# A change to a kernel

A Trainium2 kernel in raw Bass. Each change is traced through the code before it is run; then its result is given, and at the end why.

## The inputs

From the reference program:

~~~python
kernel_name = 'mk_recurrent_d2_jaxref_r8_f5b4fe'
~~~

The reference program's inputs, by name, type and shape:

~~~text
L0_attn_hidden_states: float32 [8, 256, 256]
L0_attn_Wq: float32 [3072, 256]
L0_attn_Wk: float32 [3072, 256]
L0_attn_Wv: float32 [2048, 256]
L0_attn_Wo: float32 [256, 2048]
L0_ffn_wq_gate: int32 [704, 256]
L0_ffn_s_gate: float32 [704]
L0_ffn_wq_up: int32 [704, 256]
L0_ffn_s_up: float32 [704]
L0_ffn_wq_down: int32 [256, 704]
L0_ffn_s_down: float32 [256]
L1_attn_w_qkv: float32 [768, 256]
L1_attn_q_norm_w: float32 [16]
L1_attn_k_norm_w: float32 [16]
L1_attn_w_proj: float32 [256, 256]
L1_attn_b_proj: float32 [256]
L1_ffn_router_w: float32 [8, 256]
L1_ffn_gate_w: float32 [8, 256, 176]
L1_ffn_up_w: float32 [8, 256, 176]
L1_ffn_down_w: float32 [8, 176, 256]
L1_ffn_s_gate_w: float32 [256, 352]
L1_ffn_s_gate_b: float32 [352]
L1_ffn_s_up_w: float32 [256, 352]
L1_ffn_s_up_b: float32 [352]
L1_ffn_s_down_w: float32 [352, 256]
L1_ffn_s_down_b: float32 [256]
~~~

## The kernel

This version passes the check below. Parts that the changes do not touch are left out, as marked.

~~~python
from contextlib import ExitStack
import math
import concourse.bass as bass
from concourse import mybir
F32 = mybir.dt.float32
F32R = mybir.dt.float32r
I32 = mybir.dt.int32
ALU = mybir.AluOpType
ACT = mybir.ActivationFunctionType
AX = mybir.AxisListType
P = 128
D = 256
KC = D // P
NTOK, SEQ, BATCH = 2048, 256, 8
NT = NTOK // P
STEP = 512
NSTEP = NTOK // STEP
# ... lines 18 to 23 left out
HT = 6
# ... lines 25 to 29 left out
MT = 14
ME = E * I1 // P
# ... lines 32 to 35 left out
NSH = MT - ME
# ... lines 37 to 45 left out
def product(pe, out, lhs, rhs, first, last):
    (lh, ll), (rh, rl) = lhs, rhs
    pe.matmul(out, lh, rh, start=first, stop=False)
# ... lines 49 to 68 left out
class Shared:
    def __init__(self, nc, ctx):
# ... lines 71 to 77 left out
        self.bias, self.half_bias = n.sb("bias", [P, NSH, 2]), n.sb("half_bias", [P, NSH])
# ... lines 79 to 114 left out
def stage_first(nc, a, sh, s0, xn_dram, g_dram, wgu_dram, wd_dram, w1_dram, wp_dram):
    wg_in, wu_in, wd_in, scale_in, scale_rest_in, sd_in = (a[k] for k in ("wg", "wu", "wd", "scale", "scale_rest", "sd"))
    STEPS = (2, 3, 0, 1)
    L = HT * NSTEP
# ... lines 119 to 123 left out
    for i in range(len(PIECES)):
        PIECE_AT.setdefault(min(3 + i * 20 // len(PIECES), L - 2), []).append(i)
# ... lines 126 to 128 left out
    with ExitStack() as ctx:
# ... lines 130 to 149 left out
        S = {s: n.sem(s) for s in ("ones_set", "table_set", "id_in", "own", "consts", "ve_ready", "rs_ready", "xn_ready", "turned", "xs_hi", "xs_lo",
                                   "scale_in", "sd_in", "padded", "w_hi", "w_lo", "d_hi", "d_lo", "nqk_raw", "up_full", "act_ready",
                                   "prod", "hid_hi", "hid_lo", "down_done", "y_ready", "y_act", "y_out",
                                   "const_in", "piece_hi", "piece_lo", "rw_hi", "const_done")}
# ... lines 154 to 170 left out
        with nc.Block() as block:
            @block.sync
            def _(sp):
# ... lines 174 to 218 left out
                for K in range(3, L):
# ... lines 220 to 242 left out
            def _(pool):
# ... lines 244 to 251 left out
                for K in range(L):
# ... lines 253 to 266 left out
            def _(act):
# ... lines 268 to 296 left out
                for K in range(L):
# ... lines 298 to 325 left out
            def _(dve):
# ... lines 327 to 390 left out
                for K in range(L):
# ... lines 392 to 419 left out
            def _(pe):
# ... lines 421 to 463 left out
                for K in range(L):
# ... lines 465 to 470 left out
                down(L - 2)
                down(L - 1)
                keep_busy(pe, G[1], ones[:, 0:P], ones[:, :], 18)
def stage_attention0(nc, a, sh, s0, l1, xn_dram, g_dram, w1_dram, wp_dram, wgu_dram):
# ... lines 475 to 484 left out
    def slot_jobs(st, u):
        own = st if u < 5 else st + 1
        before = [(FIRST[u], own)] if 0 <= own < NST else []
        after = []
        if u in turns(st) and st + 1 < NST:
            after = [("r" + "kq"[turns(st).index(u)] + str(half), st + 1) for half in range(2)]
# ... lines 491 to 522 left out
    with ExitStack() as ctx:
# ... lines 524 to 544 left out
        S = {s: n_.sem(s) for s in (
            "w_hi", "w_lo", "job_full", "job_free", "job_hi", "rot_add", "rot_hi", "rot_lo", "score_full",
            "max_ready", "exp_ready", "sum_inv", "norm_ready", "turn_full", "turn_hi", "turn_free", "pv_done", "out_hi",
            "out_free", "zeroed", "own", "half_ready", "gated", "merged")}
# ... lines 549 to 559 left out
        with nc.Block() as block:
            @block.sync
            def _(sp):
# ... lines 563 to 569 left out
                def load_chunks(first, count):
                    for i in range(max(first, 0), min(first + count, len(CHUNK_SLOT))):
# ... lines 572 to 694 left out
            def _(act):
# ... lines 696 to 720 left out
                for st, u in SLOTS:
                    n = UN * st + u
                    first, second = slot_jobs(st, u)
# ... lines 724 to 727 left out
                    for job in first:
# ... lines 729 to 743 left out
            def _(dve):
                dve.memset(sk[DR:P, 1, :, :].bitcast(F32), 0.0).then_inc(S["zeroed"], 1)
                def job_out(job):
                    name, d = job
                    bank, i = PJ[JOB[job] % NJ], int(name[-1])
                    if name[0] == "r":
                        q = name[1]
                        half = int(name[2])
                        if half == 0 and d >= 1:
# ... lines 753 to 755 left out
                        for s in range(2):
                            m = dve.tensor_tensor(rot[q][:, 2 * half + s, :].rearrange("p (b n) -> p b n", b=2),
                                                  bank[:, :].rearrange("p (b n) -> p b n", b=2),
                                                  tab[:, 2 * "qk".index(q) + (s if half == 0 else 1 - s), :].unsqueeze(1)
# ... lines 760 to 803 left out
                for st, u in SLOTS:
                    n = UN * st + u
                    first, second = slot_jobs(st, u)
# ... lines 807 to 821 left out
                    for job in first:
# ... lines 823 to 841 left out
            def _(pe):
# ... lines 843 to 864 left out
                        if name == "rk0" and d >= 2:
                            pe.wait_ge(x_in[d % 2], 16 * (d // 2))
                        if name[0] == "r":
                            wcol = W_R + 512 * "kq".index(name[1]) + 256 * int(name[2])
                        else:
                            wcol = w_nope(name)
                        for c in range(KC):
                            m = product(pe, bank[:, :], w2(wcol + c * P, wcol + (c + 1) * P), x2(d, c, 0, STEP), c == 0, c == KC - 1)
                    m.then_inc(S["job_full"], 1)
                def scores(n):
                    d, h, bb = n // UN, n % UN // 2, n % 2
                    if n >= 2:
                        pe.wait_ge(S["exp_ready"], n - 1)
                    if n == 0:
                        pe.wait_ge(S["zeroed"], 1)
                    if bb == 0:
                        pe.wait_ge(S["job_free"], max(JOB[f"q{h}", d], JOB[f"k{h}", d]) + 1)
                        pe.wait_ge(kstack_in[h], KDMA * (d + 1))
                        pe.wait_ge(qstack_in[h], QDMA * (d + 1))
                    for t in range(2):
                        out = PS[n % 2][:, t * SEQ:(t + 1) * SEQ]
                        a, z = bb * SEQ + t * P, bb * SEQ
                        product(pe, out, (qn[:, h % 2, 0, a:a + P], qn[:, h % 2, 1, a:a + P]),
                                (kn[:, h % 2, 0, z:z + SEQ], kn[:, h % 2, 1, z:z + SEQ]), True, False)
                        pe.matmul(out, sq[:, h, a:a + P], sk[:, 0, h, z:z + SEQ], start=False, stop=False)
                        i = pe.matmul(out, sq[:, h, a:a + P], sk[:, 1, h, z:z + SEQ], start=False, stop=True)
                    i.then_inc(S["score_full"], 1)
                def turn(n):
                    pe.wait_ge(S["norm_ready"], n + 1)
                    if n >= 1:
                        pe.wait_ge(S["turn_free"], n)
                    for kc in range(2):
                        for t in range(2):
                            i = pe.transpose(PT[:, kc * SEQ + t * P:kc * SEQ + (t + 1) * P], pr[:, n % 2, t, kc * P:(kc + 1) * P],
                                             ident[:, :])
                    i.then_inc(S["turn_full"], 1)
                def values(n):
                    d, h, bb = n // UN, n % UN // 2, n % 2
                    pe.wait_ge(S["turn_free"], n + 1)
                    if bb == 0:
                        if n >= 2:
                            pe.wait_ge(S["out_free"], n // 2)
                        pe.wait_ge(S["job_free"], JOB["v3", d] + 1)
                    for kc in range(2):
                        vv = [v[:, d % 2, s, 2 * bb + kc, h * DV:(h + 1) * DV] for s in range(2)]
                        pp = [pt[:, n % 2, s, kc * SEQ:(kc + 1) * SEQ] for s in range(2)]
                        i = product(pe, PO[:, bb * SEQ:(bb + 1) * SEQ], vv, pp, kc == 0, kc == 1)
                    i.then_inc(S["pv_done"], 1)
                def rest(bank, count):
                    keep_busy(pe, bank, sh.wh[:, W_O:W_O + P], sh.wh[:, W_O:W_O + 512], count)
                for st, u in SLOTS:
                    n = UN * st + u
                    first, second = slot_jobs(st, u)
                    if n == -1:
                        rest(PO, 8)
                    if 0 <= n + 1 < N:
                        scores(n + 1)
                    for job in first:
                        do_job(job)
                    if n == N - 1:
                        pe.wait_ge(S["exp_ready"], N - 1)
                        rest(PS[(N - 2) % 2], 7)
                    if 0 <= n < N:
                        turn(n)
                    if n == -2:
                        rest(PO, 8)
                    if n == N + 1:
                        rest(PS[(N - 2) % 2], 5)
                    for job in second:
                        do_job(job)
                    if 0 <= n - 1 < N:
                        values(n - 1)
                rest(PS[(N - 2) % 2], 9)
def stage_layer1(nc, sh, l1, wgu_dram, wd_dram, ct_dram, qs_dram, ks_dram, out):
    N = BATCH * H1
    L = MT * NSTEP
    NJ, NPS, NSTK, NGU, ND, NCB, NHID = 3, 1, 4, 3, 3, 3, 3
    PER_LOAD = 2
    SLOTS = range(-H1, N + 5)
    T, Q, V, S_, P_, LOG, CMB, GU, DH = 4, 12, 12, 4, 12, 20, 4, 12, 6
# ... lines 945 to 951 stand in the diff
        if b + 1 < BATCH and u in (0, 1, 5):
# ... lines 953 to 961 stand in the diff
        if r in (0, 7 if s == 0 else 5) and 0 <= s < NSTEP:
            jobs.append(("L" if r == 0 else "C", s))
        return jobs
    def cost(job):
        return COST[job[0]] if job[0] in COST else S_
    PIECES = [x for K in range(L + 2) for x in (("g", K), ("G", K), ("D0", K - 2), ("u", K), ("U", K), ("D1", K - 2))
              if x[1] >= 0 and not (K >= L and x[1] == K)]
    ITEMS, left, credit = {}, list(PIECES), 0.0
    for n in SLOTS:
        ITEMS[n] = attn_jobs(n)
        if n >= -12:
            credit += (SLOT_GOAL - UNIT if n >= 0 else EARLY_GOAL) - sum(cost(j) for j in ITEMS[n])
            if left and left[0][0] in "GU":
                credit -= cost(left[0])
                ITEMS[n] = [left.pop(0)] + ITEMS[n]
            while left and (credit >= cost(left[0]) / 2 or n == SLOTS[-1]):
                credit -= cost(left[0])
                ITEMS[n] = ITEMS[n] + [left.pop(0)]
        ITEMS[n].sort(key=lambda item: item in (("X0", 0), ("X1", 0)))
    for s in range(NSTEP):
        items = ITEMS[2 * H1 * s - 12]
        first = items.index(("L", s))
        behind = [i for i, x in enumerate(items) if i > first and x[0][0] not in "Dgu"]
        last = behind[2] if len(behind) > 2 else len(items)
        items[first:last] = [("l", s)] + items[first + 1:last] + [("L", s)]
    AT = {item: n for n in SLOTS for item in ITEMS[n]}
    ORDER = [("T", 0)] + [item for n in SLOTS for item in ITEMS[n] if item[0][0] not in "Dgul"]
    JOB = {item: i for i, item in enumerate(ORDER)}
    LOAD_AT = {2 * PER_LOAD * i - (4 if i else 5): i for i in range(N // (2 * PER_LOAD))}
    U_AT = {n: [K for K in range(L) if AT["U", K] == n] for n in SLOTS}
    HID_AT = {n: [K for K in range(L) if AT["U", K] + 1 == n] for n in SLOTS}
    SUM_AT = {AT["D1", MT * (s + 1) - 1] + 1: s for s in range(NSTEP)}
    MERGE_AT = {max(n + 2, 2 * H1 * (s + 1) + 6) + 2 * i: (s, i) for n, s in SUM_AT.items() for i in range(4)}
    def halves(n):
        k = (len(ITEMS[n]) + 1) // 2
        return ITEMS[n][:k], ITEMS[n][k:]
    def step_of(K):
        return divmod(K, MT)
    def is_shared(K):
        return K % MT < NSH
    def routed_before(K):
        s, k = step_of(K)
        return s * ME + max(k - NSH, 0)
    def shared_before(K):
        s, k = step_of(K)
        return s * NSH + min(k, NSH)
    def experts(t):
        first, last = t * P // I1, (t * P + P - 1) // I1
        return [(e, max(e * I1 - t * P, 0), min((e + 1) * I1 - t * P, P)) for e in range(first, last + 1)]
    CB_COUNT, at = [], [0] * NCB
    for j in range(ME * NSTEP):
        at[j % NCB] += 16 * len(experts(j % ME))
        CB_COUNT.append(at[j % NCB])
    with ExitStack() as ctx:
        n_ = Names(nc, ctx, "l1_")
        x1, ident, w, wp, pt, wgu, xt = sh.x1, sh.ident, l1.w, l1.wp, l1.pt, l1.wgu, l1.xt
        s1 = n_.sb("s1", [P, 2, TT, D])
        xs = n_.sb("xs", [P, 2, 2, KC, STEP], F32R)
        qk, sqr = n_.sb("qk", [P, 2, TB, D]), n_.sb("sqr", [P, 2, TB, D])
        ss, rq, tq, three_halves = (n_.sb(s, [P, 4 * H1]) for s in ("ss", "rq", "tq", "three_halves"))
        tqk = n_.sb("tqk", [P, 2, 2, 2, SEQ], F32R)
        zq, sk = n_.sb("zq", [P, 2, NSTK, SEQ], F32R), n_.sb("sk", [P, NSTK, SEQ], F32R, shift=OFF)
        vc = n_.sb("vc", [P, 2, TB, H1, D1], F32R)
        vp = n_.sb("vp", [P, TB, VG, VBLK], F32R, shift=OFF)
        pr = n_.sb("pr", [P, 3, 2, SEQ])
        ot = n_.sb("ot", [P, 2, VG, SEQ], F32R, shift=OFF)
        nb, sm, ri = (n_.sb(s, [P, 3, 2]) for s in ("nb", "sm", "ri"))
        gt, ga = n_.sb("gt", [P, 2, STEP]), n_.sb("ga", [P, 2, STEP])
        gz = n_.sb("gz", [P, STEP])
        hid = n_.sb("hid", [P, NHID, 2, STEP], F32R, shift=OFF)
        wd = n_.sb("wd", [P, ND, 2, D], F32R)
        cb = n_.sb("cb", [P, NCB, STEP])
        lg, eq, oh, oh2 = (n_.sb(s, [P, TT, E]) for s in ("lg", "eq", "oh", "oh2"))
        m1 = n_.sb("m1", [P, TT])
        ct = n_.sb("ct", [E, STEP])
        y, yt = n_.sb("y", [P, 2, 2 * D]), n_.sb("yt", [P, 2, 2 * D])
        PJ = [n_.ps(f"job{i}") for i in range(NJ)]
        PS = [n_.ps(f"score{i}") for i in range(NPS)]
        PT = n_.ps("turn")
        PO = n_.ps("out")
        Y = [n_.ps(f"down{i}") for i in range(2)]
        job_free = [n_.sem(f"job_free{i}") for i in range(NJ)]
        gu_in = l1.gu_in
        zq_in, sk_in = ([n_.sem(f"{s}_in{i}") for i in range(NSTK // PER_LOAD)] for s in ("zq", "sk"))
        tqk_out = [n_.sem(f"tqk_out{i}") for i in range(2)]
        d_in, cb_in = ([n_.sem(f"{s}_in{i}") for i in range(3)] for s in ("d", "cb"))
        ct_stored = [n_.sem(f"ct_stored{i}") for i in range(2)]
        S = {s: n_.sem(s) for s in (
            "own", "consts", "zeroed", "vp_zeroed", "job_full", "xs_hi", "v_hi", "spread",
            "sq_ready", "ms_ready", "newton", "q_scaled", "k_scaled", "turned_hi",
            "score_full", "max_ready", "exp_ready", "sum_inv", "norm_ready", "turn_full", "turn_hi", "turn_free",
            "pv_done", "out_hi", "out_free", "tanh_ready", "gate_done", "cmul", "hid_hi", "hid_lo", "down_done",
            "lg_exp", "cm_ready", "y_ready", "y_tanh", "y_act", "gated", "merged", "last_merged", "stored")}
        def wait_free(engine, item):
            i = JOB[item]
            engine.wait_ge(job_free[i % NJ], i // NJ + 1)
        def wait_full(engine, item):
            engine.wait_ge(S["job_full"], JOB[item] + 1)
        def by_head(sums, r, q):
            return sums[:, 2 * H1 * r:2 * H1 * (r + 1)].rearrange("p (g q) -> p g q", q=q)
        def stack_of(i):
            return i % (NSTK // PER_LOAD)
        def bank_of(item):
            return PJ[JOB[item] % NJ] if item in JOB else None
        def free_of(item):
            return job_free[JOB[item] % NJ]
        def tokens(m, t):
            at = (m % 2) * SEQ + t * P
            return slice(at, at + P)
        def wait_merged(engine, s):
            engine.wait_ge(S["merged"], 2 * s + 2)
        with nc.Block() as block:
            @block.sync
            def _(sp):
                def load_gu(K):
                    if K >= NGU:
                        sp.wait_ge(S["job_full"], JOB["U", K - NGU] + 1)
                    sp.dma_start(wgu[:, K % NGU].bitcast(F32), wgu_dram[K % MT]).then_inc(gu_in[K % NGU], 16)
                def load_d(K):
# ... lines 1081 to 1091 stand in the diff
                    j = routed_before(K)
                    if j >= NCB:
                        sp.wait_ge(S["cmul"], j - NCB + 1)
                    for e, lo, hi in experts(k - NSH):
                        sp.dma_start(cb[lo:hi, j % NCB, :], ct_dram[s % 2, e:e + 1, :].broadcast_to([hi - lo, STEP]))\
# ... lines 1097 to 1111 stand in the diff
                    for h in range(2):
                        own = qs_dram[m % 2, half, h, j:j + PER_LOAD].rearrange("p d c n -> (d c) p n")
                        for base in (64 * h, 64 * h + 32):
                            sp.dma_start(zq[base:base + 32, h, at, :].bitcast(F32), own)                               .then_inc(zq_in[stack_of(i)], 16)
                    own = ks_dram[m % 2, half, :, :, :, j:j + PER_LOAD].rearrange("h c d p n -> (h c d) (p n)")
                    sp.dma_start(sk[:, at, :].bitcast(F32).rearrange("r p n -> r (p n)"),
                                  own.unsqueeze(1).broadcast_to([4 * D1, 2, PER_LOAD * SEQ])).then_inc(sk_in[stack_of(i)], 16)
                def transfers(n):
                    m, u = n // H1 + 1, n % H1
                    if m < BATCH and u - 1 in X_AT(m):
                        store_stack(m, X_AT(m).index(u - 1))
                    if n in LOAD_AT:
                        load_stack(LOAD_AT[n])
                def store(s):
                    for i in range(2):
                        if (s, i) == (NSTEP - 1, 1):
                            sp.wait_ge(S["last_merged"], 1)
                        else:
                            sp.wait_ge(S["merged"], 2 * s + i + 1)
                        sp.dma_start(out[s, i * 2 * P:(i + 1) * 2 * P].rearrange("(t p) d -> p t d", p=P),
                                     x1[:, s * TT + 2 * i:s * TT + 2 * i + 2, :]).then_inc(S["stored"], 16)
                due = [SLOTS[0]]
                def stack_until(n):
                    while due[0] <= n:
# ... lines 1136 to 1154 stand in the diff
                        store((K - 26) // MT)
                stack_until(SLOTS[-1])
                store(NSTEP - 1)
                sp.wait_ge(S["stored"], 32 * NSTEP)
            @block.gpsimd
            def _(pool):
                def pow_x(m):
                    pool.wait_ge(l1.ve_ready, m + 1)
                    pool.tensor_tensor(l1.rs[:, :], l1.ve[:, :], l1.mhalf[:, :], ALU.pow).then_inc(l1.rs_ready, 1)
                def root_rms(m, i):
                    if i == 0:
                        pool.wait_ge(S["ms_ready"], 2 * m + 2)
                    k = m * 12 + 4 * i
                    pool.tensor_tensor(tq[:, :], rq[:, :], rq[:, :], ALU.mult).then_inc(S["newton"], 1)
                    pool.wait_ge(S["newton"], k + 1)
                    pool.tensor_tensor(tq[:, :], tq[:, :], ss[:, :], ALU.mult).then_inc(S["newton"], 1)
                    pool.wait_ge(S["newton"], k + 2)
                    pool.tensor_tensor(tq[:, :], three_halves[:, :], tq[:, :], ALU.subtract).then_inc(S["newton"], 1)
                    pool.wait_ge(S["newton"], k + 3)
                    pool.tensor_tensor(rq[:, :], rq[:, :], tq[:, :], ALU.mult).then_inc(S["newton"], 1)
                    if i < 2:
                        pool.wait_ge(S["newton"], k + 4)
                def spread(m, a):
                    if a == 0:
                        wait_free(pool, ("V", m))
                        pool.wait_ge(S["v_hi"], m + 1)
                    if m == 0 and a == 0:
                        pool.wait_ge(S["vp_zeroed"], 1)
                    if m >= 1:
                        pool.wait_ge(S["pv_done"], H1 * (m - 1) + 4 * a + 4)
                    for part in range(2):
                        to = vp[:, :, a, :].rearrange("p t (e w) -> p t e w", w=VSTRIDE)[:, :, :, part * D1:(part + 1) * D1]
                        i = pool.tensor_copy(to, vc[:, part, :, 4 * a:4 * a + 4, :])
                    i.then_inc(S["spread"], 1)
                def normalise(n):
                    pool.wait_ge(S["sum_inv"], n + 1)
                    e = pr[:, n % 3]
                    pool.tensor_tensor(e, e, ri[:, n % 3, :].unsqueeze(2).broadcast_to([P, 2, SEQ]), ALU.mult)\
                        .then_inc(S["norm_ready"], 1)
                def combine(K):
                    j = routed_before(K)
                    wait_free(pool, ("U", K))
                    pool.wait_ge(cb_in[j % NCB], CB_COUNT[j])
                    pool.tensor_tensor(ga[:, K % 2, :], ga[:, K % 2, :], cb[:, j % NCB, :], ALU.mult).then_inc(S["cmul"], 1)
                def hid_lo(K):
                    pool.wait_ge(S["hid_hi"], K + 1)
                    pool.tensor_tensor(hid[:, K % NHID, 1, :], ga[:, K % 2, :], hid[:, K % NHID, 0, :], ALU.subtract).then_inc(S["hid_lo"], 1)
                def gate_out(s, i):
                    yy = y[:, i, :].rearrange("p (t d) -> p t d", t=2)
                    pool.wait_ge(S["y_act"], 2 * s + i + 1)
                    wait_free(pool, ("P1", 2 * s + i))
                    pool.tensor_tensor(yy, yy, s1[:, s % 2, 2 * i:2 * i + 2, :], ALU.mult).then_inc(S["gated"], 1)
                def merge(s, i):
                    at = slice(s * TT + 2 * i, s * TT + 2 * i + 2)
                    yy = y[:, i, :].rearrange("p (t d) -> p t d", t=2)
                    pool.wait_ge(S["gated"], 2 * s + i + 1)
                    pool.tensor_tensor(x1[:, at, :], x1[:, at, :], yy, ALU.add).then_inc(S["merged"], 1)
                pool.memset(three_halves[:, :], 1.5).then_inc(S["consts"], 1)
                pool.wait_ge(S["consts"], 1)
                pool.wait_ge(l1.xn_ready, 2)
                pool.memset(vp[:, :, :, :].bitcast(F32), 0.0).then_inc(S["vp_zeroed"], 1)
                pool.wait_ge(S["vp_zeroed"], 1)
                pool.memset(zq[64:P, 0].bitcast(F32), 0.0).then_inc(S["zeroed"], 1)
                pool.wait_ge(S["zeroed"], 1)
                pool.memset(zq[0:64, 1].bitcast(F32), 0.0).then_inc(S["zeroed"], 1)
                pool.wait_ge(S["zeroed"], 2)
                for n in SLOTS:
                    b, u = divmod(n, H1)
                    if b + 1 < BATCH:
                        if u in (4, 5, 6):
                            root_rms(b + 1, u - 4)
                        if u in (6, 11, 15):
                            spread(b + 1, (u - 6 + 1) // 5)
                    if u == 2 and 0 <= b < BATCH:
                        spread(b, 3)
                    if u == 15 and 0 <= b + 1 and b + 3 < BATCH:
                        pow_x(b + 3)
                    if n in MERGE_AT and MERGE_AT[n][0] < NSTEP - 1:
                        s, i = MERGE_AT[n]
                        (merge if i % 2 else gate_out)(s, i // 2)
                    if 0 <= n + 1 < N:
                        normalise(n + 1)
                    for K in HID_AT[n]:
                        hid_lo(K)
                    for K in U_AT[n]:
                        if not is_shared(K):
                            combine(K)
                gate_out(NSTEP - 1, 0)
                merge(NSTEP - 1, 0)
            @block.scalar
            def _(act):
                def job_out(item):
                    name, m = item
                    bank = bank_of(item)
                    if name == "T":
                        wait_full(act, item)
                        act.activation(xs[:, m // 2 % 2, 0, :, (m % 2) * SEQ:(m % 2 + 1) * SEQ],
                                       bank[:, :].rearrange("p (c n) -> p c n", c=KC), ACT.Copy).then_inc(S["xs_hi"], 1)
                    elif name == "V":
                        wait_full(act, item)
                        if m >= 1:
                            act.wait_ge(S["spread"], VG * m)
                        act.activation(vc[:, 0].rearrange("p t h d -> p (t h d)"), bank[:, :], ACT.Copy).then_inc(S["v_hi"], 1)
                    elif name[0] == "Q":
                        wait_full(act, item)
                        if m >= 1:
                            act.wait_ge(S["ms_ready"], 2 * m)
                        act.activation(sqr[:, :, int(name[1]), :], bank[:, :].rearrange("p (r n) -> p r n", r=2), ACT.Square).then_inc(S["sq_ready"], 1)
                        if m >= 1 and name == "Q0":
                            wait_full(act, ("X1", m - 1))
                        act.activation(qk[:, :, int(name[1]), :], bank[:, :].rearrange("p (r n) -> p r n", r=2), ACT.Copy)\
                           .then_inc(free_of(item), 1)
                    elif name[0] == "X":
# ... lines 1268 to 1274 stand in the diff
                        wait_full(act, item)
# ... lines 1276 to 1281 stand in the diff
                            if is_shared(m - 2):
                                act.wait_ge(S["gate_done"], shared_before(m - 2) + 1)
                            else:
                                wait_free(act, ("G", m - 2))
                        if is_shared(m):
                            k = m % MT
                            if shared_before(m) >= 1:
                                act.wait_ge(S["gate_done"], shared_before(m))
                            act.activation(gz[:, :], bank[:, :], ACT.Identity, bias=sh.half_bias[:, k:k + 1], scale=0.5)
                            act.activation(gt[:, m % 2, :], bank[:, :], ACT.Tanh, bias=sh.half_bias[:, k:k + 1], scale=0.5)\
                               .then_inc(free_of(item), 1)
                        else:
                            act.activation(gt[:, m % 2, :], bank[:, :], ACT.Tanh, scale=0.5).then_inc(S["tanh_ready"], 1)
                def exps(n):
                    act.wait_ge(S["max_ready"], n + 1)
                    if n >= 3:
                        act.wait_ge(S["turn_full"], n - 2)
                    for t in range(2):
                        i = act.activation(pr[:, n % 3, t, :], PS[n % NPS][:, t * SEQ:(t + 1) * SEQ], ACT.Exp,
                                           bias=nb[:, n % 3, t:t + 1], accum_out=sm[:, n % 3, t:t + 1])
                    i.then_inc(S["exp_ready"], 1)
                def turn_hi(n):
                    act.wait_ge(S["turn_full"], n + 1)
                    if n >= 2:
                        act.wait_ge(S["pv_done"], n - 1)
                    act.activation(pt[:, n % 2, 0, :], PT[:, :], ACT.Copy).then_inc(S["turn_hi"], 1)
                def out_hi(g):
                    act.wait_ge(S["pv_done"], 4 * g + 4)
                    if g >= VG:
                        wait_full(act, ("P1", g // VG - 1))
                    act.activation(ot[:, 0, g % VG, :], PO[:, 0:SEQ], ACT.Copy).then_inc(S["out_hi"], 1)
                def hid_hi(K):
                    if is_shared(K):
                        wait_free(act, ("U", K))
                    else:
                        act.wait_ge(S["cmul"], routed_before(K) + 1)
                    if K >= NHID:
                        act.wait_ge(S["down_done"], 2 * (K - NHID) + 2)
                    act.activation(hid[:, K % NHID, 0, :], ga[:, K % 2, :], ACT.Copy).then_inc(S["hid_hi"], 1)
                def y_tanh(s):
                    for i in range(2):
                        act.wait_ge(S["y_ready"], 2 * s + i + 1)
                        act.activation(yt[:, i, :], y[:, i, :], ACT.Tanh, scale=0.5).then_inc(S["y_tanh"], 1)
                job_out(("T", 0))
                for n in SLOTS:
                    b, u = divmod(n, H1)
                    s, r = divmod(n + 12, 2 * H1)
                    first, second = halves(n)
                    if 0 <= n - 2 < N:
                        turn_hi(n - 2)
                    if r == 1 and 0 <= s < NSTEP:
                        wait_free(act, ("L", s))
                        act.activation(lg[:, :, :], lg[:, :, :], ACT.Exp).then_inc(S["lg_exp"], 1)
                    if n >= 6 and (n - 6) % 4 == 0 and (n - 6) // 4 < VG * BATCH:
                        out_hi((n - 6) // 4)
                    if 0 <= n + 1 < N:
                        exps(n + 1)
                    for item in first:
                        job_out(item)
                    for K in HID_AT[n]:
                        hid_hi(K)
                    for item in second:
                        job_out(item)
                    if n in SUM_AT:
                        y_tanh(SUM_AT[n])
            @block.vector
            def _(dve):
                steps = [0]
                def own(i):
                    steps[0] += 1
                    i.then_inc(S["own"], 1)
                    dve.wait_ge(S["own"], steps[0])
                def stats_x(m):
                    dve.wait_ge(l1.rs_ready, m)
                    stats_rows(dve, own, l1, x1[:, m * TB:(m + 1) * TB, :]).then_inc(l1.ve_ready, 1)
                def norm_x(m):
                    dve.wait_ge(l1.rs_ready, m + 1)
                    root_rows(dve, own, l1)
                    wait_full(dve, ("T", m - 1))
                    norm_rows(dve, l1, x1[:, m * TB:(m + 1) * TB, :]).then_inc(l1.xn_ready, 1)
                def job_out(item):
# ... lines 1363 to 1373 left out
                    elif name[0] == "X":
                        half = int(name[1])
                        dve.wait_ge(S["turned_hi"], 2 * m + half + 1)
                        dve.scalar_tensor_tensor(out=tqk[:, half, 0, 1, :], in0=bank[:, 0:SEQ], scalar=sh.nqk[:, 0:1],
                                                 in1=tqk[:, half, 0, 0, :], op0=ALU.mult, op1=ALU.subtract)
                        dve.tensor_tensor(tqk[:, half, 1, 1, :], bank[:, SEQ:2 * SEQ], tqk[:, half, 1, 0, :], ALU.subtract).then_inc(free_of(item), 1)
# ... lines 1380 to 1387 left out
                    elif name == "L":
# ... lines 1389 to 1439 left out
                def routing(s, part):
# ... lines 1441 to 1456 left out
                    else:
# ... lines 1458 to 1460 left out
                        if s >= 1:
                            wait_full(dve, ("C", s - 1))
# ... lines 1463 to 1480 left out
                for n in SLOTS:
                    b, u = divmod(n, H1)
                    first, second = halves(n)
# ... lines 1484 to 1496 left out
                    if n >= 6 and (n - 6) % 4 == 0 and (n - 6) // 4 < VG * BATCH:
# ... lines 1498 to 1500 left out
                    if 0 <= b + 1 and b + 3 < BATCH and u == 14:
                        stats_x(b + 3)
                    if 0 <= b and b + 2 < BATCH and u == 0:
                        norm_x(b + 2)
                    if b + 1 < BATCH:
# ... lines 1506 to 1514 left out
                    for item in first:
# ... lines 1516 to 1526 left out
                wait_free(dve, ("P1", BATCH - 1))
# ... lines 1528 to 1530 left out
            def _(pe):
                def do_item(item):
                    name, m = item
                    if name[0] == "D":
                        half = int(name[1])
                        s, k = step_of(m)
                        pe.wait_ge(S["hid_lo"], m + 1)
                        pe.wait_ge(d_in[m % ND], 16 * (m // ND + 1))
                        if k == 0 and s >= 1:
                            pe.wait_ge(S["y_ready"], 2 * (s - 1) + half + 1)
                        wh, wl = (wd[:, m % ND, q, :] for q in range(2))
                        for tt in (2 * half, 2 * half + 1):
                            o = Y[half][:, (tt % 2) * D:(tt % 2 + 1) * D]
# ... lines 1544 to 1569 left out
                    elif name[0] == "X":
                        half = int(name[1])
                        pe.wait_ge(S["q_scaled"], m + 1)
                        pe.wait_ge(S["k_scaled"], m + 1)
                        for part in range(2):
                            for t in range(TB):
                                at = half * P
# ... lines 1577 to 1594 left out
                    elif name == "C":
# ... lines 1596 to 1598 left out
                    else:
                        s, k = step_of(m)
# ... lines 1601 to 1653 left out
                for n in SLOTS:
                    first, second = halves(n)
                    if 0 <= n + 1 < N:
                        scores(n + 1)
                    for item in first + second:
                        if item == ("l", 0):
                            rest(PO, 5)
                        if item == ("P0", BATCH - 1):
# ... lines 1662 to 1667 left out
def program(nc, a, out):
# ... lines 1669 to 1674 left out
    ct = nc.dram_tensor("ct_scratch", [2, E, STEP], F32, kind="Internal").ap()
    qs = nc.dram_tensor("qs_scratch", [2, 2, 2, 4, D1, 2, SEQ], F32, kind="Internal").ap()
    ks = nc.dram_tensor("ks_scratch", [2, 2, 2, 2, D1, 4, SEQ], F32, kind="Internal").ap()
    with ExitStack() as ctx:
# ... lines 1679 to 1684 left out
        stage_layer1(nc, sh, l1, wgu, wd, ct, qs, ks, out)
def tile_weights(gate, up, down):
    import numpy as np
    order = list(range(ME, MT)) + list(range(ME))
# ... lines 1689 to 1708 left out
def group_weights(wq, wk, wv, wo):
# ... lines 1710 to 1713 left out
    for g in range(NG):
        chunks = []
        for w in (wk, wq):
            rows = w[H * DN + g * HG * DR:H * DN + (g + 1) * HG * DR].reshape(HG, 2, HALF, D)
            chunks.append(np.concatenate([features(rows[:, r].reshape(HG * HALF, D)) for r in range(2)], axis=1))
        v = features(wv[g * HG * DV:(g + 1) * HG * DV])
        chunks += [v[:, :CHUNK], v[:, CHUNK:]]
        for pair in range(HG // 2):
            for w in (wq, wk):
                heads = [g * HG + 2 * pair + i for i in range(2)]
                chunks.append(np.concatenate([features(w[h * DN:(h + 1) * DN]) for h in heads], axis=1))
        o = wo[:, g * HG * DV:(g + 1) * HG * DV].T.reshape(HG, DV, D).transpose(1, 0, 2).reshape(P, -1)
        chunks += [o[:, :CHUNK], o[:, CHUNK:]]
        groups.append(np.stack(chunks))
    return np.ascontiguousarray(np.stack(groups))
def kernel(**inputs):
# ... lines 1730 to 1736 left out
    data = {
# ... lines 1738 to 1752 left out
        "shared_bias": _np.pad(shared, ((0, MT * P - MW), (0, 0))).reshape(NSH, P, 2),
# ... lines 1754 to 1764 left out
    return r.results[0]["out_x"].reshape(BATCH, SEQ, D)
~~~

## The check

Each version is built for the chip and then run in the instruction-level simulator with its race detector on. The run must end, and the outputs must be finite and agree with the reference within bounds. A version can fail by a data race, a semaphore race, a deadlock, NaN or inf, wrong values, a read of memory that it has not written, or a refusal by the build. The simulator fills memory that was never written with NaN and refuses most reads of bytes that still belong to an earlier tile. The race detector takes semaphore waits and drains, with what follows from them, as order. Queue order serves between TensorE's matmuls and transposes, except in the row-tile case below; on another engine it does not order a compute instruction's write after an earlier compute instruction's read, whatever the distance. It also counts as data races, when nothing orders them, two engines on one PSUM bank and 32-partition quadrant, reads included; two matmuls from different row tiles of one tiling mode into one bank and quadrant; and two Pool instructions in which different Q7 cores both read or both write the same 16 partitions, the cores being counted from each operand's start partition. A wait on an engine's compute instruction covers its earlier compute instructions. Most reads of SBUF or PSUM bytes last written under another tensor's name are refused, padding included.

## Change 1, to the kernel above

~~~diff
--- before.py
+++ after.py
@@ -945,7 +945,7 @@
     COST = {"T": T, "Q0": Q, "Q1": Q, "V": V, "P0": P_, "P1": P_, "L": LOG, "C": CMB, "g": GU // 2, "G": GU // 2, "u": GU // 2, "U": GU // 2, "D0": DH, "D1": DH}
     UNIT, SLOT_GOAL, EARLY_GOAL = 10, 28.7, 18
     def X_AT(m):
-        return (8, 9) if m == 0 else (9, 13)
+        return (8, 9) if m == 0 else (9, 10)
     def attn_jobs(n):
         b, u = divmod(n, H1)
         jobs = []
@@ -953,9 +953,8 @@
             jobs.append((("Q0", "Q1", None, None, None, "V")[u], b + 1))
         if u == 3 and b + 2 < BATCH:
             jobs.append(("T", b + 2))
-        first = 3 if b == BATCH else 4
-        if u in (first, first + 1) and b >= 1:
-            jobs.append((f"P{u - first}", b - 1))
+        if u in (3, 4) and b >= 1:
+            jobs.append((f"P{u - 3}", b - 1))
         if b + 1 < BATCH and u in X_AT(b + 1):
             jobs.append((f"X{X_AT(b + 1).index(u)}", b + 1))
         s, r = divmod(n + 12, 2 * H1)
@@ -1081,11 +1080,7 @@
                     if K >= ND:
                         sp.wait_ge(S["down_done"], 2 * (K - ND) + 2)
                     sp.dma_start(wd[:, K % ND].bitcast(F32), wd_dram[K % MT]).then_inc(d_in[K % ND], 16)
-                def store_combine(s):
-                    wait_free(sp, ("C", s))
-                    if s >= 2:
-                        sp.wait_ge(S["cmul"], ME * (s - 1))
-                    sp.dma_start(ct_dram[s % 2], ct[:, :]).then_inc(ct_stored[s % 2], 16)
+                def wait_combine(s):
                     sp.wait_ge(ct_stored[s % 2], 16 * (s // 2 + 1))
                 def load_cb(K):
                     s, k = step_of(K)
@@ -1097,15 +1092,16 @@
                           .then_inc(cb_in[j % NCB], 16)
                 def store_stack(m, half):
                     wait_free(sp, (f"X{half}", m))
-                    for low in range(2):
-                        sp.dma_start(qs_dram[m % 2, half, :, :, :, low].rearrange("h p d n -> (h p d) n"), tqk[:, half, 0, low, :].bitcast(F32))                           .then_inc(tqk_out[half], 16)
-                        sp.dma_start(ks_dram[m % 2, half, :, low].rearrange("h d p n -> (d p) h n"), tqk[:, half, 1, low, :].bitcast(F32))                           .then_inc(tqk_out[half], 16)
+                    sp.dma_start(qs_dram[m % 2, half].rearrange("h p d l n -> (h p d) (l n)"),
+                                 tqk[:, half, 0, :, :].rearrange("r l n -> r (l n)").bitcast(F32)).then_inc(tqk_out[half], 16)
+                    sp.dma_start(ks_dram[m % 2, half].rearrange("h l d p n -> (d p) h l n"), tqk[:, half, 1, :, :].bitcast(F32))\
+                      .then_inc(tqk_out[half], 16)
                 def load_stack(i):
                     pair = i * PER_LOAD
                     m, p = divmod(pair, H1 // 2)
                     at = slice(pair % NSTK, pair % NSTK + PER_LOAD)
                     if p % 4 == 0:
-                        sp.wait_ge(tqk_out[p // 4], 16 * 4 * (m + 1))
+                        sp.wait_ge(tqk_out[p // 4], 16 * 2 * (m + 1))
                     if pair >= NSTK:
                         sp.wait_ge(S["score_full"], 2 * (pair + PER_LOAD - NSTK))
                     half, j = divmod(p, 4)
@@ -1136,19 +1132,16 @@
                         transfers(due[0])
                         due[0] += 1
                 for K in range(L + 1):
-                    s, k = step_of(K)
-                    first_combine = k == NSH + 1 and s == 0
-                    if 2 <= K < L and not (k == NSH + 2 and s == 0):
+                    if 2 <= K < L:
                         stack_until(AT["U", K - NGU] if K >= NGU else SLOTS[0])
                         load_gu(K)
                     if K >= 1:
                         stack_until(AT["D1", K - 1 - ND] if K > ND else SLOTS[0])
                         load_d(K - 1)
-                    if first_combine:
-                        load_gu(K + 1)
+                    s, k = step_of(K)
                     if k == NSH + 1 and s < NSTEP:
                         stack_until(AT["C", s])
-                        store_combine(s)
+                        wait_combine(s)
                     if K >= 1 and not is_shared(K - 1):
                         load_cb(K - 1)
                     if K >= 26 and (K - 26) % MT == 0:
@@ -1268,7 +1261,7 @@
                         half = int(name[1])
                         wait_full(act, item)
                         if m >= 1:
-                            act.wait_ge(tqk_out[half], 16 * 4 * m)
+                            act.wait_ge(tqk_out[half], 16 * 2 * m)
                         act.activation(tqk[:, half, 0, 0, :], bank[:, 0:SEQ], ACT.Copy, scale=sh.nqk[:, 0:1])
                         act.activation(tqk[:, half, 1, 0, :], bank[:, SEQ:2 * SEQ], ACT.Copy).then_inc(S["turned_hi"], 1)
                     elif name == "C":
@@ -1276,6 +1269,10 @@
                         if m >= 1:
                             act.wait_ge(ct_stored[(m - 1) % 2], 16 * ((m - 1) // 2 + 1))
                         act.activation(ct[:, :], bank[0:E, :], ACT.Copy, scale=0.5).then_inc(free_of(item), 1)
+                        wait_free(act, item)
+                        if m >= 2:
+                            act.wait_ge(S["cmul"], ME * (m - 1))
+                        act.dma_start(ct_dram[m % 2], ct[:, :]).then_inc(ct_stored[m % 2], 16)
                     elif name == "G":
                         wait_full(act, item)
                         if m >= 2:
~~~

### Trace

**1. Inventory of the hunks.**
- `X_AT`: job X1 of batches m>=1 moves from u=13 to u=10. This reorders `ITEMS`, `ORDER` and `JOB`.
- `attn_jobs`: P0 and P1 run at u=3,4 for every b. Before, they ran at 4,5 except for b==BATCH.
- `store_combine` becomes `wait_combine`: SP only waits on `ct_stored`.
- `store_stack`: four DMAs per half become two. Touches `tqk`, `qs_dram`, `ks_dram`, `tqk_out`.
- `load_stack`: the `tqk_out` target goes from 64(m+1) to 32(m+1).
- SP loop: the early `load_gu(K+1)` at the first combine is gone.
- ACT "X": the target goes from 64m to 32m.
- - ACT "C": new lines, being a wait on its own free, a `cmul` wait and the DMA of `ct`.

**2. X1 at u=10.** PE still waits `q_scaled` and `k_scaled` >= m+1 for X1, exactly as for X0 one slot earlier, so its operands are as ready as X0's. `transfers(n)` derives the store slot from `X_AT(m).index(u - 1)`, so X0 stores at u=10 and X1 at u=11. For m=0 they stay at u=9,10, that is n=-7,-6.

`LOAD_AT` puts load i at n=4i-5. With i=4m that is n=16m-5, also u=11. Inside `transfers` the store comes first, and it waits only for X1 at PE slot 10. The load's own target is half 0, already stored. Half 1 loads at i=4m+2, n=16m+3. For i=0, n=-4 lies after both stores. No slot waits on a later one here.

**3. Is scratch overwritten while still being read?** `qs_dram[m % 2]` was last loaded for batch m-2. PE consumes those loads in scores that wait `zq_in` and `sk_in`, all before X of batch m at slot 16(m-1)+9 or +10. The store follows `wait_free(sp, (f"X{half}", m))`, which descends from that PE point. The order is semaphore-backed.

**4. P at u=3,4.** The last output group of batch b-1 is g=4b-1, and ACT's `out_hi` for it is at n=4g+6=16b+2, u=2. P0 now follows in slot 3. For b==BATCH the same relative slots were already in use. ACT's slot-2 `out_hi` needs `pv_done` 16b, from values that slot 2 or earlier must supply.

The next `out_hi`, g=4b at slot 16b+6, waits P1 of batch b-1, now at slot 16b+4, which is earlier than before. `gate_out` waits `("P1", 2*s+i)` by job index, and the index is recomputed. PE's P branch and DVE's evacuation are left out; their waits cannot be checked line by line. The printed consumers all look the index up in `JOB`.

**5. The L shuffle.** L sits at n=32s-12, u=4. `items.index(("L", s))` still finds it. P1 replaces P0 in front of it. The shuffle puts `("l", s)` in L's place and moves L behind up to two later bank jobs, so nothing is lost from the list.

**6. Do the merged q store's layouts match?** `qs_dram[m % 2, half]` has dims h,p,d,l,n = 2,4,16,2,256. `(h p d) (l n)` gives [128,512]. The source `tqk[:, half, 0, :, :]` is [128,2,256], flattened to [128,512]. Row r=(h p d) and column l·256+n equal the old per-`low` mapping.

**7. The merged k store.** The destination "(d p) h l n" is [64,2,2,256] and the source is [128,2,256]; both hold 65,536 elements. Traversed in order, source row r=2·(dp)+h, then l, then n. The old pair [64,2,256] against [128,256] also gave r=2·(dp)+h. The values land alike.

Is a fourth dim too many? Strides are dp 256, h 32768, l 16384, n 1. Since 32768=2·16384, h and l fold to [16384,4], leaving three dims. The source folds to 128 rows of 512. Runs are 256 elements on the DRAM side, so descriptors stay far below 65,535 per engine. The Trainium skill does not say how the builder pairs unequal shapes. The old pair was unequal in the same way, which bears on acceptance without proving it.

**8. Counts.** Each (m, half) now adds 2·16=32 to `tqk_out[half]`. Load wants 32(m+1) and ACT wants 32m before overwriting. First trip: load m=0 wants 32, ACT m=1 wants 32. Last: m=7 wants 256. The full total proves both DMAs landed, and the next pair is issued only after ACT's wait.

**9. The ct DMA on ACT.** Queue order would not make the activation's `ct` write visible to the DMA. `wait_free(act, item)` closes this: the activation's `.then_inc(free_of(item), 1)` must fire first. That bank's next increment requires PE to reuse the bank after the same value, so no other increment can meet the wait. ACT may issue hardware-generated DMAs, and source and destination are both [E, STEP] F32.

The overwrite of `ct` by C(m) waits `ct_stored[(m-1) % 2]`, an existing line. `ct_dram[m % 2]` is protected by `cmul` >= ME(m-1): for m=2 all ME combines of step 0, for m=3 also those of step 1. `combine` waits `cb_in`, so the loads have finished.

**10. Does ACT's `cmul` wait deadlock?** C(2) is at n=57 and C(3) at n=89. By the piece budget, about 18.7 per slot less attention against 36 per K, step 0 ends near slot 25 and step 1 near 60. The combines sit well before ACT's stall point.

**11. SP without the early `load_gu`.** SP at K=NSH+1 now waits for C(0) at n=-5 before it loads gu NSH+2. Could PE need that weight before C(0)? Packing by hand: n=-12 credit -2, none; -11 g0; -10 G0,u0,U0; -9 g1,G1,u1; -8 U1,g2 (X0 sorted last); -7 G2,D0_0; -6 u2,U2,D1_0; -5 C(0), then g3,G3,D0_1. Before C(0) only K<=2 is needed.

NSH's value is not printed. Even at NSH=1, K=2 has already loaded gu 2 and d 1. The stores for n=-7,-6 wait on X0 and X1, which also need no later load. For s=1, C is at n=25, where PE is near K=14 while loads reach 14+NSH+1. No cycle appears.

**12. cb reads.** `wait_combine(s)` wants 16(s//2+1): 16,16,32,32. It precedes every step-s `load_cb`, so the DRAM read follows the ACT store by semaphore. `ct_stored[0]`'s second increment needs the step-0 combines, hence SP's first wait has passed.

**13. Forecast.** No fault was found. The riskiest new access is ACT's DMA reading `ct` right after the activation, closed by `wait_free(act, item)`, with the `cmul` line covering `ct_dram`. Remaining doubt is the k store's unequal four-dim pairing and the unseen P lines. The version is expected to pass.

Verdict before the run: it passes the check (chance of passing: 85 in 100).

### Result

The version passed the check. It also gave the right result on a Trainium2 chip.

## Why change 1 passed

A near version deadlocked:

~~~text
DeadlockException: Deadlock detected!
simulate(): machine quiescent with 25 timeline(s) still parked — deadlock:
  core 0 I-12554: parked on SemWait { wait: SyncWait { sync_type: semaphore, id: 195, ant_name: Some("l1_job_free1"), wait_mode: sem_ge_imm, wait_value: Some(11), wait_reg: None }, receive_overhead_ns: 0 }
  core 0 I-13220: parked on SemWait { wait: SyncWait { sync_type: semaphore, id: 228, ant_name: Some("l1_sum_inv"), wait_mode: sem_ge_imm, wait_value: Some(11), wait_reg: None }, receive_overhead_ns: 35 }
[cut]
~~~

From that version to this one:

~~~diff
--- before.py
+++ after.py
@@ -1095,7 +1095,6 @@
                     sp.dma_start(qs_dram[m % 2, half].rearrange("h p d l n -> (h p d) (l n)"),
                                  tqk[:, half, 0, :, :].rearrange("r l n -> r (l n)").bitcast(F32)).then_inc(tqk_out[half], 16)
-                    for low in range(2):
-                        sp.dma_start(ks_dram[m % 2, half, :, low].rearrange("h d p n -> (d p) h n"), tqk[:, half, 1, low, :].bitcast(F32))\
-                          .then_inc(tqk_out[half], 16)
+                    sp.dma_start(ks_dram[m % 2, half].rearrange("h l d p n -> (d p) h l n"), tqk[:, half, 1, :, :].bitcast(F32))\
+                      .then_inc(tqk_out[half], 16)
                 def load_stack(i):
                     pair = i * PER_LOAD
@@ -1103,5 +1102,5 @@
                     at = slice(pair % NSTK, pair % NSTK + PER_LOAD)
                     if p % 4 == 0:
-                        sp.wait_ge(tqk_out[p // 4], 16 * 3 * (m + 1))
+                        sp.wait_ge(tqk_out[p // 4], 16 * 2 * (m + 1))
                     if pair >= NSTK:
                         sp.wait_ge(S["score_full"], 2 * (pair + PER_LOAD - NSTK))
@@ -1263,5 +1262,5 @@
                         wait_full(act, item)
                         if m >= 1:
-                            act.wait_ge(tqk_out[half], 16 * 4 * m)
+                            act.wait_ge(tqk_out[half], 16 * 2 * m)
                         act.activation(tqk[:, half, 0, 0, :], bank[:, 0:SEQ], ACT.Copy, scale=sh.nqk[:, 0:1])
                         act.activation(tqk[:, half, 1, 0, :], bank[:, SEQ:2 * SEQ], ACT.Copy).then_inc(S["turned_hi"], 1)
~~~

Merging DMAs changes what one store adds to `tqk_out[half]`, and three places must agree: the store, the load's wait and ACT's wait. Here `store_stack` issues one q and one k DMA per half, so each batch adds 2·16=32. Before ACT overwrites `tqk` it waits `act.wait_ge(tqk_out[half], 16 * 2 * m)`, exactly what the m earlier batches post.

The near version had one q DMA and two k DMAs, so 48 per batch, while ACT still asked `16 * 4 * m`. At m=1 ACT needs 64 and batch 0 posted 48. The missing increments could come only from batch 1's store, which first does `wait_free(sp, (f"X{half}", m))`. That free follows `turned_hi`, which ACT posts after the wait, so the cycle closes. The rule comes from the code.

The message fits, though its printed part does not show ACT's wait on `tqk_out`. The parked `l1_sum_inv` wait for 11 is `normalise(10)`, issued in slot n=9, the slot of X0 for batch 1. It is likely a downstream victim. Packed by hand, `ORDER` puts X0 of batch 1 at index 31, so `l1_job_free1` at 11 is that job's own free, the one the cycle withholds.

The other risk, ACT's new DMA of `ct`, is closed by `wait_free(act, item)`, and the `cmul` wait guards `ct_dram`.

The trace in hindsight. Step 8 decided it: 32 per batch and half, with both waits at multiples of 32. It recounts correctly, and it is the point where the near version broke.

Step 2 is false on load slots. It says "load i at n=4i-5", but the key gives 4i-4 for i>=1 and -5 only for i=0. So "n=16m-5, also u=11" should be 16m-4, u=12; "For i=0, n=-4" should be -5; "n=16m+3" should be 16m+4. Every load still follows its store, so the conclusion stands.

Step 7 left the pairing of unequal shapes open; the result settles that the build accepts it and the values land. Step 4 rested on left-out PE and DVE P lines, and the pass settles them for this version.

To carry over. When DMAs that increment one semaphore are merged, recount the increments per round and check every wait on that semaphore, including the wait by the engine that overwrites the source buffer.
